# A change to a kernel

A Trainium2 kernel in Tile for eight cores. Each change is traced through the code before it is run; then its result is given, and at the end why.

## The inputs

From the reference program:

~~~python
kernel_name = 'mk_sandwich_d1_jaxref_r4_d6cbc8'
~~~

The reference program's inputs, by name, type and shape, before any split over the cores:

~~~text
L0_attn_x: bfloat16 [4, 1024, 256]
L0_attn_W_in: bfloat16 [512, 256]
L0_attn_conv_w: bfloat16 [256, 3]
L0_attn_W_x: bfloat16 [96, 256]
L0_attn_W_dt: bfloat16 [256, 64]
L0_attn_b_dt: bfloat16 [256]
L0_attn_A_log: bfloat16 [256, 16]
L0_attn_D_param: bfloat16 [256]
L0_attn_W_C: bfloat16 [256, 16]
L0_attn_W_out: bfloat16 [256, 256]
L0_ffn_gate_w: bfloat16 [8, 256]
L0_ffn_W1: bfloat16 [8, 256, 1024]
L0_ffn_b1: bfloat16 [8, 1024]
L0_ffn_W2: bfloat16 [8, 1024, 256]
L0_ffn_b2: bfloat16 [8, 256]
L0_ffn_sW1: bfloat16 [256, 1024]
L0_ffn_sb1: bfloat16 [1024]
L0_ffn_sW2: bfloat16 [1024, 256]
L0_ffn_sb2: bfloat16 [256]
~~~

## The kernel

This version passes the check below. Parts that the changes do not touch are left out, as marked.

~~~python
from concourse import mybir
import concourse.bass as bass
from concourse.replica_groups import get_hbm_peer, logical_to_physical_core_id
from concourse.kernels.custom_comms.operand import get_peer_info
from concourse.libnrt import PhysicalAddress
F32 = mybir.dt.float32
BF = mybir.dt.bfloat16
ALU = mybir.AluOpType
AF = mybir.ActivationFunctionType
POOL = mybir.EngineType.Pool
ENG = mybir.EngineType
T, D, N, R, H, F, E = 1024, 256, 16, 64, 256, 1024, 8
L = 512
NCH = T // L
HL = L // 2
TB = HL // 128
KS = 4
C = 96
EPS = 1e-5
DTEPS = 1e-5
def input_shard_spec():
    return {
        "L0_attn_x": (("core_a", "core_b"), None, None),
        "L0_attn_W_dt": ("hbm", None),
        "L0_attn_b_dt": ("hbm",),
        "L0_attn_A_log": ("hbm", None),
        "L0_attn_D_param": ("hbm",),
        "L0_attn_W_C": ("hbm", None),
    }
def rank_pa(arm, r):
    base = arm.logical - arm.logical % 8
    phys = logical_to_physical_core_id(base + r, arm.node_id_4)
    return PhysicalAddress.from_phys(phys % 128, node_id=arm.node_id_4)
def kernel(tc, ins, outs):
    nc = tc.nc
    from contextlib import ExitStack
    with ExitStack() as ctx:
        _body(ctx, tc, nc, ins, outs)
def _body(ctx, tc, nc, ins, outs):
    I = lambda n: ins["L0_attn_" + n]
    G = lambda n: ins["L0_ffn_" + n]
    V, S, P_, PE = nc.vector, nc.scalar, nc.gpsimd, nc.tensor
    cst = ctx.enter_context(tc.sbuf_pool(name="cst", bufs=1))
    drm = ctx.enter_context(tc.tile_pool(name="drm", bufs=1, space=bass.MemoryType.DRAM))
    wk = ctx.enter_context(tc.sbuf_pool(name="wk", bufs=2))
    ps = ctx.enter_context(tc.psum_pool(name="ps", bufs=1))
    def psum(tag, shape, dt=F32):
        return ps.tile(shape, dt, name=tag, tag=tag, bufs={"w": 4, "bx": 2, "ss": 1, "acc": 1}[tag])
# ... lines 49 to 51 left out
    xt = wk.tile([128, 8, D], BF, name="xt", tag="p4", bufs=4)
    xv = x.rearrange("(j p) d -> p j d", p=128)
    nc.sync.dma_start(out=xt[:, 0:3], in_=xv[:, 0:3])
    nc.scalar.dma_start(out=xt[:, 3:5], in_=xv[:, 3:5])
    win = cst.tile([128, 4, D], BF, name="win")
    Win = I("W_in")
    cw = cst.tile([128, 2, 3], BF, name="cw")
    wxd = cst.tile([64, D], BF, name="wxd")
    wxb = cst.tile([16, D], BF, name="wxb")
    wxc = cst.tile([16, D], BF, name="wxc")
    wdt = cst.tile([128, R], BF, name="wdt")
    wc = cst.tile([128, N], BF, name="wc")
    vec = cst.tile([128, 2], BF, name="vec")
    alog = cst.tile([128, N], BF, name="alog")
    gw = cst.tile([8, H], BF, name="gw")
    nc.sync.dma_start(out=cw[:], in_=I("conv_w").rearrange("(k p) j -> p k j", p=128))
    nc.scalar.dma_start(out=win[:], in_=Win.rearrange("(k p) d -> p k d", p=128))
    wout = cst.tile([128, 2, D], BF, name="wout")
    nc.scalar.dma_start(out=wout[:], in_=I("W_out").rearrange("(k p) d -> p k d", p=128))
    nc.scalar.dma_start(out=alog[:], in_=I("A_log")[:, :])
    nc.sync.dma_start(out=wdt[:], in_=I("W_dt")[:, :])
    nc.sync.dma_start(out=wc[:], in_=I("W_C")[:, :])
    nc.sync.dma_start(out=wxd[:], in_=I("W_x")[0:64, :])
    nc.scalar.dma_start(out=wxb[:], in_=I("W_x")[64:80, :])
    nc.sync.dma_start(out=wxc[:], in_=I("W_x")[80:96, :])
    nc.sync.dma_start(out=gw[:], in_=G("gate_w")[:, :])
    with nc.allow_non_contiguous_dma(reason="per-partition vectors"):
# ... lines 79 to 81 left out
    xres = cst.tile([128, NCH, TB, D], BF, name="xres")
# ... lines 83 to 86 left out
    yr = cst.tile([128, NCH, HL], BF, name="yr")
    b1 = cst.tile([8, E, 128], BF, name="b1")
    nc.sync.dma_start(out=b1[:], in_=G("b1").rearrange("e (k f) -> k e f", k=8))
    sb1 = cst.tile([8, 128], BF, name="sb1")
    nc.sync.dma_start(out=sb1[:], in_=G("sb1").rearrange("(k f) -> k f", k=8))
    b2 = cst.tile([8, H], BF, name="b2")
    nc.sync.dma_start(out=b2[0:8], in_=G("b2")[:, :])
    sb2 = cst.tile([1, H], BF, name="sb2")
    nc.sync.dma_start(out=sb2[:], in_=G("sb2").rearrange("(o f) -> o f", o=1))
    sw1 = cst.tile([128, 2, F], BF, name="sw1")
    nc.sync.dma_start(out=sw1[:], in_=G("sW1").rearrange("(k p) f -> p k f", p=128))
    sw2 = cst.tile([128, 8, H], BF, name="sw2")
    nc.sync.dma_start(out=sw2[:], in_=G("sW2").rearrange("(k p) f -> p k f", p=128))
    big = drm.tile([NCH, 128, 8, TB, D], BF, name="big")
    w1 = cst.tile([128, E, 2, F], BF, name="w1")
    w2 = cst.tile([128, E, 8, H], BF, name="w2")
    def load_experts(es, after=None):
        for e in es:
            for dst, src in ((w1[:, e], G("W1")[e].rearrange("(k p) f -> p k f", p=128)),
                             (w2[:, e], G("W2")[e].rearrange("(k p) f -> p k f", p=128))):
                d = nc.sync.dma_start(out=dst, in_=src)
                if after is not None:
                    tc.add_manual_dep(d.ins, after.ins.name,
                                      mybir.DependencyInfo(mybir.DependencyClass.Sync, mybir.DependencyReason.DATA),
                                      reason="keeps the queues free for the exchange")
    load_experts(range(4))
    ident = cst.tile([128, 128], BF, name="ident")
    xnT = wk.tile([128, 2, T + 2], BF, name="xnT", tag="xnT", bufs=1)
    mhalf = cst.tile([128, 8], F32, name="mhalf")
    one1 = cst.tile([128, 1], F32, name="one1")
    zr = cst.tile([1, 128], BF, name="zr")
    tri = cst.tile([128, 128], BF, name="tri")
    ones = cst.tile([128, 128], BF, name="ones")
    io = cst.tile([128, C], F32, name="io")
    iob = cst.tile([128, C], BF, name="iob")
    sl = cst.tile([128, N], BF, name="sl")
    mv = cst.tile([128, 8, 2], F32, name="mv")
    rs = cst.tile([128, 8], F32, name="rs")
    cwf = cst.tile([128, 2, 3], F32, name="cwf")
    dg = cst.tile([128, 2, 3, 128], BF, name="dg")
    wcv = wk.tile([128, 2, 2, 3, 128], BF, name="wcv", tag="Pm", bufs=1)
    wdtT = cst.tile([64, 128], BF, name="wdtT")
    wcT = cst.tile([16, 128], BF, name="wcT")
    wbg = cst.tile([128, 48], BF, name="wbg")
    wbT = wbg[:, 0:32].rearrange("p (k n) -> p k n", k=2)
    gT = wbg[:, 32:48].rearrange("p (k n) -> p k n", k=2)
    wdc = cst.tile([128, 2, 2, 128], BF, name="wdc")
    vecf = cst.tile([128, 2], F32, name="vecf")
    xs = cst.tile([128, 2, T], BF, name="xs")
    sp = cst.tile([128, T], F32, name="sp")
    sz = cst.tile([128, NCH, TB, D], BF, name="sz")
    wzT = cst.tile([128, 2, D], BF, name="wzT")
    woT = cst.tile([128, 2, D], BF, name="woT")
    gsn = cst.tile([128, 8], F32, name="gsn")
    bT = cst.tile([128, 72], F32, name="bT")
    sb1T = bT[:, 64:72]
    def ln_stats(in_ap, mv_ap):
        st = wk.tile([128, 6], F32, name="st", tag="st", bufs=8)
        V.bn_stats(out=st[:], in_=in_ap)
        V.bn_aggr(out=mv_ap, in_=st[:])
    def rstd(out_ap, var_ap, eps=EPS):
        w = out_ap.shape[1]
        ve = wk.tile([128, 8], F32, name="ve", tag="ve", bufs=4)
        P_.tensor_scalar(out=ve[:, 0:w], in0=var_ap, scalar1=eps, scalar2=None, op0=ALU.add)
        P_.tensor_tensor(out=out_ap, in0=ve[:, 0:w], in1=mhalf[:, 0:w], op=ALU.pow)
    def attn_xn(lo_, hi_):
        for j in range(lo_, hi_):
            V.tensor_scalar(out=xt[:, j], in0=xt[:, j], scalar1=mv[:, j, 0:1], scalar2=rs[:, j:j + 1],
                            op0=ALU.subtract, op1=ALU.mult)
    def attn_tr(lo_, hi_, copy=None):
        j = lo_
        while j < hi_:
            w = min(2, hi_ - j)
            pt = psum("w", [128, 2, 256])
            for hb in range(2):
                for i in range(w):
                    PE.matmul(pt[:, hb, i * 128:(i + 1) * 128], xt[:, j + i, hb * 128:(hb + 1) * 128], ident[:],
                              start=True, stop=True)
            (copy or S.copy)(xnT[:, :, 1 + j * 128:1 + (j + w) * 128], pt[:, :, 0:w * 128])
            j += w
    na = cst.tile([128, N], F32, name="na")
    nab = cst.tile([128, N], F32, name="nab")
    def xs_mm(pt, t0, w, k, lo_=0, hi_=6):
        for i in range(lo_, hi_):
            hb, j = i // 3, i % 3
            PE.matmul(pt, wcv[:, hb, k, j], xnT[:, hb, t0 + j:t0 + j + w], start=i == 0, stop=i == 5)
    def tanh_(pt, w=512):
        e_ = wk.tile([128, 512], F32, name="sil", tag="f2k", bufs=4)
        S.activation(e_[:, 0:w], pt, AF.Tanh)
        return e_[:, 0:w]
    def silu_mult(out, pt, e_):
        V.scalar_tensor_tensor(out=out, in0=e_, scalar=1.0, in1=pt, op0=ALU.add, op1=ALU.mult)
    def dt_mm(t0, w):
        pt = psum("w", [128, 512])
        for k in range(2):
            PE.matmul(pt[:, 0:w], wdc[:, k, 0], xs[:, k, t0:t0 + w], start=k == 0, stop=k == 1)
        return pt
    def sp_in(pt, w):
        m = wk.tile([128, 512], F32, name="spm", tag="f2k", bufs=4)
        V.tensor_scalar(out=m[:, 0:w], in0=pt[:, 0:w], scalar1=vecf[:, 0:1], scalar2=40.0, op0=ALU.add, op1=ALU.min)
        return m
    def sp_exp(m, w):
        S.activation(m[:, 0:w], m[:, 0:w], AF.Exp)
    def sp_ln(m, w):
        S.activation(m[:, 0:w], m[:, 0:w], AF.Ln, bias=one1[:])
    def sp_out(pt, m, t0, w):
        V.scalar_tensor_tensor(out=sp[:, t0:t0 + w], in0=pt[:, 0:w], scalar=vecf[:, 0:1], in1=m[:, 0:w], op0=ALU.add, op1=ALU.max)
    def tr_weight(src, dst, sc):
        pt = psum("bx", [128, 512])
        for hb in range(2):
            for k in range(2):
                PE.matmul(pt[:, hb * 256 + k * 128:hb * 256 + (k + 1) * 128], src(k, hb), ident[:], start=True, stop=True)
        return lambda: S.activation(dst[:], pt[:].rearrange("p (h e) -> p h e", h=2), AF.Copy, scale=sc)
    def z_mm(c):
        pt = psum("w", [128, 512])
        for tb in range(TB):
            for hb in range(2):
                PE.matmul(pt[:, tb * 256:(tb + 1) * 256],
                          xnT[:, hb, bass.ds(ph * HL + (1 + c * L + tb * 128), 128)],
                          wzT[:, hb], start=hb == 0, stop=hb == 1)
        return pt
    out_v = outs[0].rearrange("b (c h j p) d -> p b h c j d", c=NCH, h=2, p=128)
    out_w = outs[0].rearrange("b (c q p) d -> p b c q d", c=NCH, p=128)
    Ans = {}
    Us = {}
    G_ = [(0, n, 0, L // 2) for n in range(KS)] + [(0, n, L // 2, L) for n in range(KS)]
    G_ += [(0, n, 0, L) for n in range(KS, N)]
    S1 = len(G_)
    G_ += [(1, n, 0, L) for n in range(N)]
    def exps(lo_, hi_):
        for s in range(lo_, hi_):
            c, n, a, b = G_[s]
            if a == 0:
                Ans[c, n] = wk.tile([128, L], F32, name="An", tag="An", bufs=16)
            S.activation(Ans[c, n][:, a:b], sp[:, c * L + a:c * L + b], AF.Exp, bias=nab[:, n:n + 1], scale=na[:, n:n + 1])
    def prep_b(c, a=0, b=L):
        pt = psum("w", [128, 512])
        for q in range(a // 128, b // 128):
            for k in range(2):
                PE.matmul(pt[:, q * 16:(q + 1) * 16], xs[:, k, c * L + q * 128:c * L + (q + 1) * 128], wbT[:, k],
                          start=k == 0, stop=k == 1)
        return pt
    def prep_b2(c, pt, a=0, b=L):
        if a == 0:
            Us[c, "bt"] = wk.tile([128, L // 128, N], BF, name="bt", tag="bt", bufs=2)
        q0, q1 = a // 128, b // 128
        V.tensor_copy(Us[c, "bt"][:, q0:q1], pt[:, q0 * 16:q1 * 16].rearrange("p (q n) -> p q n", n=N))
    def prep_u(c, a=0, b=L):
        if a == 0:
            Us[c, "u"] = wk.tile([128, L], BF, name="u", tag="u", bufs=1)
            Us[c, "uT"] = wk.tile([128, L // 128, 128], BF, name="uT", tag="uT", bufs=2)
        u, uT = Us[c, "u"], Us[c, "uT"]
        V.scalar_tensor_tensor(out=u[:, a:b], in0=sp[:, c * L + a:c * L + b], scalar=DTEPS,
                               in1=xs[:, bass.ds(vh, 1), c * L + a:c * L + b].rearrange("p o t -> p (o t)"),
                               op0=ALU.add, op1=ALU.mult)
        pt = psum("w", [128, 512])
        for q in range(a // 128, b // 128):
            PE.matmul(pt[:, q * 128:(q + 1) * 128], u[:, q * 128:(q + 1) * 128], ident[:], start=True, stop=True)
        (V.tensor_copy if c == 0 else S.copy)(uT[:, a // 128:b // 128], pt[:, a:b].rearrange("p (q d) -> p q d", d=128))
    def prep_c(c):
        pt = psum("w", [128, 512])
        for k in range(2):
            PE.matmul(pt[:], wdc[:, k, 1], xs[:, k, c * L:(c + 1) * L], start=k == 0, stop=k == 1)
        cb = wk.tile([128, L], BF, name="cb", tag="cb", bufs=2)
        S.copy(cb[:], pt[:])
        Us[c, "cb"] = cb
    def diag(s):
        if ("dg", s) in Us or s >= len(G_):
            return
        c, n, a, b = G_[s]
        q0, q1 = a // 128, b // 128
        dgb = Us["dg", s] = wk.tile([128, L // 128, 128], BF, name="dgb", tag="dgb", bufs=4)
        P_.affine_select(out=dgb[:, q0:q1], in_=Us[c, "bt"][:, q0:q1, n:n + 1].to_broadcast([128, q1 - q0, 128]),
                         compare_op=ALU.is_equal, fill=0.0, base=0,
                         pattern=[[0, q1 - q0], [-1, 128]], channel_multiplier=1)
    def heat(pt, k):
        for _ in range(k):
            PE.matmul(pt[:], ident[:], xnT[:, 0, 0:512], start=True, stop=True)
    def bx_mm(s, hot=None):
        diag(s)
        c, n, a, b = G_[s]
        bx = Us["bx", s] = psum("bx", [128, L])
        heat(bx, 1 if hot is None else hot)
        for q in range(a // 128, b // 128):
            PE.matmul(bx[:, q * 128:(q + 1) * 128], Us[c, "uT"][:, q], Us["dg", s][:, q], start=True, stop=True)
    def ss_zero(ss):
        PE.matmul(ss[:], zr[:], ones[0:1, 0:1].to_broadcast([1, L]), start=True, stop=False)
    def scan_pe(s, ss, hot=None):
        c, n, a, b = G_[s]
        def acc():
            PE.matmul(ss[:, a:b], ident[:], Us.pop(("sn", s))[:, a:b], start=c == 1 and n == 0, stop=n == N - 1)
        if n == N - 1:
            acc()
        if s + 2 < len(G_):
            bx_mm(s + 2, hot)
        if n < N - 1:
            acc()
    def scan_dve(s):
        c, n, a, b = G_[s]
        sn = Us["sn", s] = wk.tile([128, L], BF, name="sn", tag="sn", bufs=3)
        Us["last"] = V.tensor_tensor_scan(out=sn[:, a:b], data0=Ans[c, n][:, a:b], data1=Us["bx", s][:, a:b],
                             initial=0.0 if c == 0 and a == 0 else sl[:, n:n + 1], op0=ALU.mult, op1=ALU.add)
        if c + 1 < NCH and b < L:
            P_.tensor_copy(sl[:, n:n + 1], sn[:, b - 1:b])
        if (s + 3 < len(G_)) and (G_[s + 3][0], "bt") in Us:
            diag(s + 3)
        if c + 1 < NCH and b == L:
            P_.tensor_copy(sl[:, n:n + 1], sn[:, b - 1:b])
    def scan_y(c, ss):
        cs = slice(c * L, (c + 1) * L)
        cb = Us[c, "cb"]
        t1 = wk.tile([128, L], F32, name="t1", tag="f2k", bufs=4)
        V.tensor_tensor(out=t1[:], in0=ss[:], in1=cb[:], op=ALU.mult)
        y = wk.tile([128, L], BF, name="y", tag="y", bufs=2)
        V.scalar_tensor_tensor(out=y[:], in0=xs[:, bass.ds(vh, 1), cs].rearrange("p o t -> p (o t)"), scalar=vecf[:, 1:2], in1=t1[:], op0=ALU.mult, op1=ALU.add)
        return y
    def route(c, y, st):
        x1 = wk.tile([128, TB, H], F32, name="x1", tag="x1", bufs=2)
        hi = wk.tile([128, TB, H], BF, name="hi", tag="hi", bufs=2)
        xh = wk.tile([128, TB, H], BF, name="xh", tag="xh", bufs=1)
        lo = wk.tile([128, TB, H], BF, name="lo", tag="lo", bufs=1)
        gt = wk.tile([128, TB, H], F32, name="gt", tag="f2k", bufs=4)
        mv1 = wk.tile([128, 2, TB, 2], F32, name="mv1", tag="mv1", bufs=2)
        rs1 = wk.tile([128, 2, TB], F32, name="rs1", tag="rs1", bufs=2)
        pt = psum("w", [128, 512])
        if c == 0:
            heat(pt, 4)
        for tb in range(TB):
            PE.matmul(pt[:, tb * 256:(tb + 1) * 256], y[:, bass.ds(ph * HL + tb * 128, 128)], woT[:, bass.ds(ph, 1)].rearrange("p o d -> p (o d)"), start=True, stop=False)
            PE.matmul(pt[:, tb * 256:(tb + 1) * 256], yr[:, c, tb * 128:(tb + 1) * 128], woT[:, bass.ds(1 - ph, 1)].rearrange("p o d -> p (o d)"), start=False, stop=True)
        yield "proj"
        V.tensor_tensor(out=gt[:], in0=pt[:].rearrange("p (j d) -> p j d", j=TB), in1=sz[:, c], op=ALU.mult)
        for tb in range(TB):
            ln_stats(gt[:, tb], mv1[:, 0, tb])
        rstd(rs1[:, 0], mv1[:, 0, :, 1])
        yield "ln1"
        for tb in range(TB):
            V.tensor_scalar(out=gt[:, tb], in0=gt[:, tb], scalar1=mv1[:, 0, tb, 0:1], scalar2=rs1[:, 0, tb:tb + 1],
                            op0=ALU.subtract, op1=ALU.mult)
        V.tensor_tensor(out=xh[:], in0=gt[:], in1=xres[:, c], op=ALU.add)
        V.tensor_tensor(out=x1[:], in0=gt[:], in1=xres[:, c], op=ALU.add)
        xT = wk.tile([128, 2, 2, HL], BF, name="xT", tag="xT", bufs=1)
        def transp(src, dst, hot=0):
            pt = psum("w", [128, 512])
            if c == 0:
                heat(pt, hot)
            for hb in range(2):
                for tb in range(TB):
                    o = hb * HL + tb * 128
                    PE.matmul(pt[:, o:o + 128], src[:, tb, hb * 128:(hb + 1) * 128], ident[:], start=True, stop=True)
            S.copy(dst, pt[:].rearrange("p (k t) -> p k t", k=2))
        transp(xh, xT[:, 0], 6)
        V.tensor_tensor(out=lo[:], in0=x1[:], in1=xh[:], op=ALU.subtract)
        yield "xh"
        transp(lo, xT[:, 1], 1)
        for tb in range(TB):
            ln_stats(x1[:, tb], mv1[:, 1, tb])
        rstd(rs1[:, 1], mv1[:, 1, :, 1])
        yield "lo"
        pl = psum("w", [128, 512])
# ... lines 347 to 353 left out
        lg = wk.tile([128, TB, E], F32, name="lg", tag="lg", bufs=2)
# ... lines 355 to 357 left out
        m8 = wk.tile([128, TB, 8], F32, name="m8", tag="m8", bufs=2)
        i8 = wk.tile([128, TB, 8], mybir.dt.uint16, name="i8", tag="i8", bufs=2)
# ... lines 360 to 362 left out
        mk = wk.tile([128, 2, TB, E], F32, name="mk", tag="mk", bufs=2)
        mb = wk.tile([128, TB, E], BF, name="mb", tag="mb", bufs=2)
        V.tensor_tensor(out=mk[:], in0=io[:, 0:8].unsqueeze(1).unsqueeze(1).to_broadcast([128, 2, TB, E]),
                        in1=i8[:, :, 0:2].rearrange("p j k -> p k j").unsqueeze(3).to_broadcast([128, 2, TB, E]), op=ALU.is_equal)
        V.tensor_tensor(out=mb[:], in0=mk[:, 0], in1=mk[:, 1], op=ALU.add)
# ... lines 368 to 380 left out
        hT = wk.tile([128, 2, HL], BF, name="hT", tag="hT", bufs=2)
        transp(hi, hT[:], 0)
        st["hT"] = hT
        big_ = wk.tile([128, TB, E], F32, name="big_", tag="big_", bufs=2)
        V.tensor_scalar(out=big_[:], in0=mb[:], scalar1=-1024.0, scalar2=1024.0, op0=ALU.mult, op1=ALU.add)
        pos = wk.tile([128, TB, E], F32, name="pos", tag="pos", bufs=2)
        V.tensor_tensor(out=pos[:], in0=pp[:, 0:TB * 8].rearrange("p (j e) -> p j e", e=E), in1=big_[:], op=ALU.add)
        Pm = wk.tile([128, TB, E, C], BF, name="Pm", tag="Pm", bufs=1)
        posb = wk.tile([128, TB, E], BF, name="posb", tag="posb", bufs=2)
# ... lines 390 to 395 left out
        xg = wk.tile([128, 2, E, C], BF, name="xg", tag="xg", bufs=2)
# ... lines 397 to 405 left out
        df = wk.tile([128, TB], F32, name="df", tag="df", bufs=2)
        V.tensor_tensor(out=df[:], in0=m8[:, :, 0], in1=m8[:, :, 1], op=ALU.subtract)
        V.tensor_tensor(out=df[:], in0=df[:], in1=rs1[:, 1], op=ALU.mult)
        wa = wk.tile([128, TB, 2], F32, name="wa", tag="wa", bufs=2)
        th = wk.tile([128, TB], F32, name="th", tag="th", bufs=2)
        S.activation(th[:], df[:], AF.Tanh, scale=0.5)
        V.tensor_scalar(out=wa[:, :, 0], in0=th[:], scalar1=0.5, scalar2=0.5, op0=ALU.mult, op1=ALU.add)
        V.tensor_scalar(out=wa[:, :, 1], in0=th[:], scalar1=-0.5, scalar2=0.5, op0=ALU.mult, op1=ALU.add)
        wt = wk.tile([128, TB, E], F32, name="wt", tag="wt", bufs=2)
        wtb = wk.tile([128, TB, E], BF, name="wtb", tag="wtb", bufs=2)
# ... lines 416 to 419 left out
        cmx = wk.tile([1, 1], mybir.dt.int32, name="cmx", tag="cmx", bufs=2)
        V.tensor_reduce(out=cmx[:], in_=pp[0:1, TB * 8:TB * 8 + 8], op=ALU.max, axis=mybir.AxisListType.X)
        st.update(x1=x1, xg=xg, Pm=Pm, wtb=wtb, hi=hi, posb=posb, cmx=cmx)
    def shared_units(c, st):
        u = []
        st["sg"] = sg = {}
        def w1u(f2):
            if f2 == 0:
                sg["t"] = wk.tile([128, 8, HL], BF, name="sg", tag="p4", bufs=4)
            pt = psum("w", [128, 512])
            for f in range(2):
                fb = 2 * f2 + f
                for hb in range(2):
                    PE.matmul(pt[:, f * HL:(f + 1) * HL], sw1[:, hb, fb * 128:(fb + 1) * 128], st["hT"][:, hb],
                              start=hb == 0, stop=hb == 1)
            for f in range(2):
                fb = 2 * f2 + f
                S.activation(sg["t"][:, fb], pt[:, f * HL:(f + 1) * HL], AF.Gelu, bias=sb1T[:, fb:fb + 1])
        def w2u(tb):
            if tb == 0:
                st["accp"] = psum("acc", [128, TB, H])
                PE.matmul(st["accp"][:], ones[0:1, :], sb2[:].unsqueeze(1).to_broadcast([1, TB, H]), start=True, stop=False)
            for fb in range(8):
                PE.matmul(st["accp"][:, tb], sg["t"][:, fb, tb * 128:(tb + 1) * 128], sw2[:, fb], start=False, stop=False)
        return ([(0.55, lambda f2=f2: w1u(f2)) for f2 in range(4)], [(1.1, lambda tb=tb: w2u(tb)) for tb in range(TB)])
    def expert_units(c, st):
        hgs, yss = {}, {}
        def slotw():
            pw = psum("w", [128, 512])
            for e in range(E):
                for tb in range(TB):
                    PE.matmul(pw[0:C, e * 8:e * 8 + 8], st["Pm"][:, tb, e], st["wtb"][:, tb, 0:8], start=tb == 0, stop=tb == TB - 1)
            ws = st["ws"] = wk.tile([C, E * 8], F32, name="ws", tag="ws", bufs=2)
            S.copy(ws[:], pw[0:C, 0:E * 8])
        def b2u():
            pw = psum("w", [128, 512])
            for tb in range(TB):
                PE.matmul(pw[0:8, tb * 128:(tb + 1) * 128], st["wtb"][:, tb], ident[:], start=True, stop=True)
            wtT = wk.tile([8, HL], BF, name="wtT", tag="wtT", bufs=2)
            S.copy(wtT[:], pw[0:8, 0:HL])
            st["wtT"] = wtT
        def smu(e2):
            if e2 == 0:
                st["Sm"] = wk.tile([C, E, HL], BF, name="Sm", tag="p4", bufs=4)
            pt = psum("w", [128, 512])
            for e in range(2):
                for tb in range(TB):
                    o = e * HL + tb * 128
                    PE.matmul(pt[0:C, o:o + 128], st["Pm"][:, tb, 2 * e2 + e], ident[:], start=True, stop=True)
            (S.copy if c == 0 else V.tensor_copy)(st["Sm"][:, 2 * e2:2 * e2 + 2], pt[0:C, :].rearrange("p (e t) -> p e t", e=2))
        def A(e, f4):
            if f4 == 0:
                hgs[e] = wk.tile([128, 8, C], BF, name="hg", tag="hg", bufs=2)
# ... lines 473 to 484 left out
            hp = wk.tile([128, 4, C], F32, name="hp", tag="f2k", bufs=4)
# ... lines 486 to 488 left out
        def B(e):
            py = psum("w", [128, 512])
            for fb in range(8):
                PE.matmul(py[0:C, 0:H], hgs[e][:, fb], w2[:, e, fb], start=fb == 0, stop=fb == 7)
            ys = yss[e] = wk.tile([C, H], BF, name="ys", tag="ys", bufs=2)
            S.activation(ys[:], py[0:C, 0:H], AF.Copy, scale=st["ws"][:, e * 9:e * 9 + 1])
        def Dm(e):
            for tb in range(TB):
                PE.matmul(st["accp"][:, tb], st["Sm"][:, e, tb * 128:(tb + 1) * 128], yss[e][:], start=False, stop=False)
# ... lines 498 to 509 left out
        def __init__(self):
            self.q = []
        def __call__(self, us):
            while self.q and us > 0.2:
                cost, fn = self.q.pop(0)
                fn()
                us -= cost
    def overflow(c, st):
        cnt = nc.values_load(st["cmx"][0:1, 0:1], min_val=0, max_val=HL)
        with tc.If(cnt > C, preferred_fallthrough_block=False):
            with tc.For_i(0, E) as e:
                for r in range(1, -(-HL // C)):
                    posr = wk.tile([128, TB], BF, name="posr", tag="posr", bufs=1)
                    V.tensor_scalar(out=posr[:].unsqueeze(2), in0=st["posb"][:, :, bass.ds(e, 1)], scalar1=float(-r * C), scalar2=None,
                                    op0=ALU.add)
                    Pr = wk.tile([128, TB, C], BF, name="Pr", tag="Pr", bufs=1)
# ... lines 526 to 532 left out
                    xr = wk.tile([128, 2, C], BF, name="xr", tag="xr", bufs=1)
# ... lines 534 to 539 left out
                    Sr = wk.tile([C, HL], BF, name="Sr", tag="Sr", bufs=1)
                    wr = wk.tile([C, 8], F32, name="wr", tag="wr", bufs=1)
                    V.tensor_copy(Sr[:], pt[0:C, 0:HL])
                    V.tensor_copy(wr[:], pt[0:C, HL:HL + 8])
                    wr1 = wk.tile([C, 1], F32, name="wr1", tag="wr1", bufs=1)
                    V.tensor_copy(wr1[:], wr[:, bass.ds(e, 1)])
                    hg = wk.tile([128, 8, C], BF, name="hg", tag="hg", bufs=2)
                    for f4 in range(2):
# ... lines 548 to 554 left out
                        hp = wk.tile([128, 4, C], F32, name="hp", tag="f2k", bufs=4)
# ... lines 556 to 562 left out
                    ys = wk.tile([C, H], BF, name="ys", tag="ys", bufs=2)
# ... lines 564 to 568 left out
    def final(c, st):
        x1, acc = st["x1"], [st["accp"][:, tb] for tb in range(TB)]
        mv2 = wk.tile([128, TB, 2], F32, name="mv2", tag="mv2", bufs=2)
        rs2 = wk.tile([128, TB], F32, name="rs2", tag="rs2", bufs=2)
        ob = wk.tile([128, TB, H], BF, name="ob", tag="ob", bufs=2)
        of = wk.tile([128, TB, H], F32, name="of", tag="f2k", bufs=4)
# ... lines 575 to 583 left out
    def exchange(cc, send_y, send_o):
        for arm in tc.SwitchCoreId([POOL], n=128):
# ... lines 586 to 592 left out
            if send_o is not None:
                c, ob = send_o
                sem = cc.sems[NCH + c]
                if r != 0:
                    p = get_peer_info(arm.pa, rank_pa(arm, 0))
                    cc.remote_dma(big[c, :, r], ob[:], remote_sem=sem, pid=p.peer_pid,
                                  routing_id=p.peer_routing_id, dma_engine_mask=p.peer_dma_mask)
                else:
                    tot = sum(bin(get_peer_info(rank_pa(arm, q), arm.pa).peer_dma_mask).count("1") for q in range(1, 8))
                    cc.wait_inc(sem, tot, acquire=[big[c, :, 1:]])
        if send_y is not None:
            cc.wait_inc(cc.sems[send_y[0]], 16, acquire=[yr[:, send_y[0]]])
    def final_last(c, st):
        x1, acc = st["x1"], [st["accp"][:, tb] for tb in range(TB)]
        mv2 = wk.tile([128, TB, 2], F32, name="mv2", tag="mv2", bufs=2)
        rs2 = wk.tile([128, TB], F32, name="rs2", tag="rs2", bufs=2)
        nb = wk.tile([128, 1], F32, name="nb", tag="nb", bufs=1)
        ob = st["ob"] = wk.tile([128, TB, H], BF, name="ob", tag="ob", bufs=2)
        of = wk.tile([128, TB, H], F32, name="of", tag="f2k", bufs=4)
        ln_stats(acc[0], mv2[:, 0])
        rstd(rs2[:, 0:1], mv2[:, 0:1, 1])
        ln_stats(acc[1], mv2[:, 1])
        rstd(rs2[:, 1:2], mv2[:, 1:2, 1])
        V.tensor_scalar(out=of[:, 0], in0=acc[0], scalar1=mv2[:, 0, 0:1], scalar2=rs2[:, 0:1], op0=ALU.subtract, op1=ALU.mult)
        V.tensor_tensor(out=ob[:, 0], in0=of[:, 0], in1=x1[:, 0], op=ALU.add)
        V.scalar_tensor_tensor(out=nb[:], in0=mv2[:, 1, 0:1], scalar=-1.0, in1=rs2[:, 1:2], op0=ALU.mult, op1=ALU.mult)
        S.activation(of[:, 1], acc[1], AF.Identity, bias=nb[:], scale=rs2[:, 1:2])
        yield
        V.tensor_tensor(out=ob[:, 1], in0=of[:, 1], in1=x1[:, 1], op=ALU.add)
    def send_block(cc, c, ob, tb):
        for arm in tc.SwitchCoreId([POOL], n=128):
            r = arm.logical % 8
            sem = cc.sems[NCH + c + tb]
            if r != 0:
                p = get_peer_info(arm.pa, rank_pa(arm, 0))
                cc.remote_dma(big[c, :, r, tb], ob[:, tb], remote_sem=sem, pid=p.peer_pid,
                              routing_id=p.peer_routing_id, dma_engine_mask=p.peer_dma_mask)
            else:
                tot = sum(bin(get_peer_info(rank_pa(arm, q), arm.pa).peer_dma_mask).count("1") for q in range(1, 8))
                cc.wait_inc(sem, tot, acquire=[big[c, :, 1:, tb]])
    def store_block(c, ob, tb):
        o = outs[0].rearrange("b (c h j p) d -> c j p b h d", c=NCH, h=2, p=128)[c, tb]
        v = big[c, :, :, tb].rearrange("p (b h) d -> p b h d", h=2)
        with tc.If(spid == 0):
            nc.sync.dma_start(out=o[:, 0, 0], in_=ob[:, tb])
            nc.sync.dma_start(out=o[:, :, 1], in_=v[:, :, 1])
            nc.sync.dma_start(out=o[:, 1:4, 0], in_=v[:, 1:4, 0])
    def store(c, ob):
        o = outs[0].rearrange("b (c q p) d -> c p b q d", c=NCH, p=128)[c]
        with tc.If(spid == 0):
            nc.sync.dma_start(out=o[:, 0, 0:TB], in_=ob[:])
            nc.sync.dma_start(out=o[:, 0, TB:], in_=big[c, :, 1])
            for b in range(1, 4):
                nc.sync.dma_start(out=o[:, b], in_=big[c, :, 2 * b:2 * b + 2].rearrange("p h j d -> p (h j) d"))
    with tc.manual_schedule(engines={ENG.PE, ENG.Activation, ENG.DVE, ENG.Pool}):
        warm = wk.tile([128, 512], BF, name="warm", tag="y", bufs=2)
        V.memset(warm[:], 0.5)
        vh = nc.vector.partition_id() % 2
        ph = nc.tensor.partition_id() % 2
        wps = psum("acc", [128, 512])
        def warmup(k):
            for i in range(k):
                PE.matmul(wps[:], warm[:, 0:128], warm[:], start=True, stop=True)
        warmup(12)
        P_.memset(ident[:], 1.0)
        P_.affine_select(out=ident[:], in_=ident[:], compare_op=ALU.is_equal, fill=0.0, base=0,
                         pattern=[[-1, 128]], channel_multiplier=1)
        P_.memset(xnT[:, :, 0:1], 0.0)
        P_.memset(xnT[:, :, T + 1:T + 2], 0.0)
        P_.memset(mhalf[:], -0.5)
        P_.memset(one1[:], 1.0)
        P_.memset(zr[:], 0.0)
        P_.memset(ones[:], 1.0)
        P_.memset(tri[:], 1.0)
        P_.affine_select(out=tri[:], in_=tri[:], compare_op=ALU.is_gt, fill=0.0, base=0,
                         pattern=[[1, 128]], channel_multiplier=-1)
        P_.iota(io[:], [[1, C]], base=0, channel_multiplier=0, allow_small_or_imprecise_dtypes=True)
        P_.tensor_copy(iob[:], io[:])
        S.preload_act_table_set("exp_and_others")
        S.activation(na[:], alog[:], AF.Exp)
        for j in range(3):
            ln_stats(xt[:, j], mv[:, j])
        rstd(rs[:, 0:3], mv[:, 0:3, 1])
        V.tensor_copy(cwf[:], cw[:])
        def wconv(k):
            for j in range(3):
                V.tensor_scalar(out=dg[:, k, j], in0=ident[:], scalar1=cwf[:, k, j:j + 1], scalar2=0.5, op0=ALU.mult, op1=ALU.mult)
        def wconv_mm(k):
            for hb in range(2):
                pt = psum("w", [128, 512])
                PE.matmul(pt[:, 0:384], win[:, k, hb * 128:(hb + 1) * 128], dg[:, k], start=True, stop=True)
                S.copy(wcv[:, hb, k], pt[:, 0:384].rearrange("p (j e) -> p j e", j=3))
        wconv(0)
        wconv(1)
        attn_xn(0, 3)
        ev_z = tr_weight(lambda k, hb: win[:, 2 + k, hb * 128:(hb + 1) * 128], wzT, 0.5)
        ev_o = tr_weight(lambda k, hb: wout[:, k, hb * 128:(hb + 1) * 128], woT, 1.0)
        wconv_mm(0)
        ln_stats(xt[:, 3], mv[:, 3])
        attn_tr(0, 2)
        attn_tr(2, 3, V.tensor_copy)
        ln_stats(xt[:, 4], mv[:, 4])
        rstd(rs[:, 3:5], mv[:, 3:5, 1])
        V.tensor_copy(vecf[:], vec[:])
        V.tensor_scalar(out=na[:], in0=na[:], scalar1=-1.0, scalar2=None, op0=ALU.mult)
        V.tensor_scalar(out=nab[:], in0=na[:], scalar1=DTEPS, scalar2=None, op0=ALU.mult)
        wconv_mm(1)
        ptw = psum("w", [128, 512])
        PE.matmul(ptw[0:64, 0:128], wdt[:], ident[:], start=True, stop=True)
        PE.matmul(ptw[0:16, 128:256], wc[:], ident[:], start=True, stop=True)
        PE.matmul(ptw[:, 256:272], wxb[:, 0:128], ident[0:16, 0:16], start=True, stop=True)
        PE.matmul(ptw[:, 272:288], wxb[:, 128:256], ident[0:16, 0:16], start=True, stop=True)
        PE.matmul(ptw[:, 288:296], gw[:, 0:128], ident[0:8, 0:8], start=True, stop=True)
        PE.matmul(ptw[:, 296:304], gw[:, 128:256], ident[0:8, 0:8], start=True, stop=True)
        S.copy(wdtT[:], ptw[0:64, 0:128])
        S.copy(wcT[:], ptw[0:16, 128:256])
        S.copy(wbg[:], ptw[:, 256:304])
        W2 = L // 2
        px, th0 = [], {}
        def conv0(q, k):
            if k == 0:
                px.append(psum("w", [128, 2, W2]))
            xs_mm(px[q][:, k], q * W2, W2, k)
            th0[q, k] = tanh_(px[q][:, k], W2)
        def silu0(q, k):
            silu_mult(xs[:, k, q * W2:(q + 1) * W2], px[q][:, k], th0[q, k])
        conv0(0, 0)
        attn_xn(3, 5)
        conv0(0, 1)
        silu0(0, 0)
        ptw = psum("w", [128, 512])
        for k in range(2):
            PE.matmul(ptw[:, k * 256:k * 256 + 128], wxd[:, k * 128:(k + 1) * 128], wdtT[:], start=True, stop=True)
            PE.matmul(ptw[:, k * 256 + 128:k * 256 + 256], wxc[:, k * 128:(k + 1) * 128], wcT[:], start=True, stop=True)
        attn_tr(3, 5)
        V.tensor_copy(wdc[:], ptw[:].rearrange("p (k j d) -> p k j d", k=2, j=2))
        silu0(0, 1)
        conv0(1, 0)
        pda = dt_mm(0, W2)
        pb = prep_b(0, 0, W2)
        conv0(1, 1)
        ma = sp_in(pda, W2)
        S.preload_act_table_set("natural_log_exp_and_others")
        sp_exp(ma, W2)
        sp_ln(ma, W2)
        prep_b2(0, pb, 0, W2)
        for s in range(2):
            diag(s)
        silu0(1, 0)
        silu0(1, 1)
        sp_out(pda, ma, 0, W2)
        prep_u(0, 0, W2)
        ev_z()
        ev_o()
        pdb = dt_mm(W2, W2)
        pb = prep_b(0, W2, L)
        mb_ = sp_in(pdb, W2)
        exps(0, 2)
        sp_exp(mb_, W2)
        exps(2, 3)
        sp_ln(mb_, W2)
        exps(3, 4)
        bx_mm(0, 0)
        bx_mm(1, 0)
        ss = psum("ss", [128, L])
        ss_zero(ss)
        for j in range(5, 8):
            ln_stats(xt[:, j], mv[:, j])
        rstd(rs[:, 5:8], mv[:, 5:8, 1])
        scan_dve(0)
        scan_pe(0, ss, 0)
        prep_b2(0, pb, W2, L)
        sp_out(pdb, mb_, W2, W2)
        scan_dve(1)
        scan_pe(1, ss, 0)
        prep_u(0, W2, L)
        exps(4, 6)
        scan_dve(2)
        scan_pe(2, ss, 0)
        attn_xn(5, 8)
        scan_dve(3)
        scan_pe(3, ss, 0)
        attn_tr(5, 8)
        exps(6, 10)
        xs1 = [psum("w", [128, 512]) for _ in range(2)]
        cc = None
        for s in range(4, S1):
            n = s - KS
            scan_dve(s)
            scan_pe(s, ss, 0 if n < 7 else 1)
            if n < 6:
                xs_mm(xs1[n // 3][:], L, L, n // 3, 2 * (n % 3), 2 * (n % 3) + 2)
            if n == 1:
                exps(10, 12)
            if n == 2:
                S.preload_act_table_set("exp_and_others")
                e0 = tanh_(xs1[0][:])
                exps(12, 13)
                pt = psum("w", [128, 512])
                PE.matmul(pt[:, 64:72], sb1[:], ident[0:8, 0:8], start=True, stop=True)
                for e in range(E):
                    PE.matmul(pt[:, e * 8:(e + 1) * 8], b1[:, e], ident[0:8, 0:8], start=True, stop=True)
                for hb in range(2):
                    PE.matmul(pt[:, 72:80], ones[:], gT[:, hb], start=hb == 0, stop=hb == 1)
                S.copy(bT[:], pt[:, 0:72])
                S.activation(gsn[:], pt[:, 72:80], AF.Copy, scale=-1.0)
            if n == 5:
                silu_mult(xs[:, 0, L:2 * L], xs1[0][:], e0)
                e1 = tanh_(xs1[1][:])
                ptz0 = z_mm(0)
                ez0 = tanh_(ptz0[:])
                S.preload_act_table_set("natural_log_exp_and_others")
                exps(13, 15)
            if n == 7:
                silu_mult(xs[:, 1, L:2 * L], xs1[1][:], e1)
                ptd = dt_mm(L, L)
                m1 = sp_in(ptd, L)
                sp_exp(m1, L)
                sp_ln(m1, L)
                exps(15, S1)
                ptb = prep_b(1)
            if n == 8:
                silu_mult(sz[:, 0], ptz0[:].rearrange("p (j d) -> p j d", j=TB), ez0.rearrange("p (j d) -> p j d", j=TB))
            if n == 9:
                sp_out(ptd, m1, L, L)
                prep_b2(1, ptb)
                prep_c(0)
            if n == 11:
                cc = ctx.enter_context(
                    tc.collective(replica_groups=[list(range(8))], shared_outs=[yr[:], big[:]], sems=2 * NCH + 1))
            if n == 12:
                prep_u(1)
                exps(S1, S1 + 6)
        y0 = scan_y(0, ss)
        diag(S1 + 3)
        exchange(cc, (0, y0), None)
        f0, f1 = {}, {}
        ss1 = psum("ss", [128, L])
        fill = Fill()
        pend = []
        nx = [0]
        def flush(hot=None):
            while pend:
                scan_pe(S1 + pend.pop(0), ss1, hot)
        def scans(k):
            for _ in range(k):
                if nx[0] < N:
                    scan_dve(S1 + nx[0])
                    pend.append(nx[0])
                    nx[0] += 1
        scans(1)
        load_experts(range(4, E), after=Us["last"])
        scans(1)
        exps(S1 + 6, S1 + 16)
        nsc = {"proj": 0, "ln1": 1, "xh": 0, "lo": 1, "mb": 0, "pm": 2}
        for lab in route(0, y0, f0):
            flush()
            scans(nsc[lab])
            if lab == "mb":
                S.preload_act_table_set("gelu_and_others")
        def units(c, st):
            u = expert_units(c, st)
            sa, sb = shared_units(c, st)
            pick = lambda o: [u[k] for k in o.split()]
            o = "S0 B0 A20 A21 S1 S2 S3 B1 D0"
            for e in range(3, E):
                o += " A%d0 A%d1 B%d D%d" % (e, e, e - 1, e - 2)
            return pick("A00 A01 W T A10 A11") + sa + sb + pick(o + " B7 D6 D7")
        fill.q = units(0, f0)
        fill(0.9)
        flush(0)
        while nx[0] < N:
# ... lines 865 to 867 left out
            if nx[0] == 9:
                prep_c(1)
                ptz1 = z_mm(1)
                ez1 = tanh_(ptz1[:])
            if nx[0] == 11:
                silu_mult(sz[:, 1], ptz1[:].rearrange("p (j d) -> p j d", j=TB), ez1.rearrange("p (j d) -> p j d", j=TB))
# ... lines 874 to 886 left out
        for _, fn in sa[0:2] + pick("A00 A01"):
# ... lines 888 to 899 left out
        for _ in fin:
# ... lines 901 to 906 left out
~~~

## The check

Each version is built for the chip and then run in the instruction-level simulator with its race detector on. The run must end, and the outputs must be finite and agree with the reference within bounds. A version can fail by a data race, a semaphore race, a deadlock, NaN or inf, wrong values, a read of memory that it has not written, or a refusal by the build. The simulator fills memory that was never written with NaN and refuses most reads of bytes that still belong to an earlier tile. Tile gives a tile its slot at its first write; tiles of one tag take their slots in the order in which the code first writes them, while other ready work may be reordered; a deadlock over slots is found when the kernel is built.

## Change 1, to the kernel above

~~~diff
--- before.py
+++ after.py
@@ -14,7 +14,7 @@
 NCH = T // L
 HL = L // 2
 TB = HL // 128
-KS = 4
+KS = 5
 C = 96
 EPS = 1e-5
 DTEPS = 1e-5
@@ -192,11 +192,11 @@
     def sp_out(pt, m, t0, w):
         V.scalar_tensor_tensor(out=sp[:, t0:t0 + w], in0=pt[:, 0:w], scalar=vecf[:, 0:1], in1=m[:, 0:w], op0=ALU.add, op1=ALU.max)
     def tr_weight(src, dst, sc):
-        pt = psum("bx", [128, 512])
+        pt = psum("w", [128, 512])
         for hb in range(2):
             for k in range(2):
                 PE.matmul(pt[:, hb * 256 + k * 128:hb * 256 + (k + 1) * 128], src(k, hb), ident[:], start=True, stop=True)
-        return lambda: S.activation(dst[:], pt[:].rearrange("p (h e) -> p h e", h=2), AF.Copy, scale=sc)
+        S.activation(dst[:], pt[:].rearrange("p (h e) -> p h e", h=2), AF.Copy, scale=sc)
     def z_mm(c):
         pt = psum("w", [128, 512])
         for tb in range(TB):
@@ -653,7 +653,7 @@
         def warmup(k):
             for i in range(k):
                 PE.matmul(wps[:], warm[:, 0:128], warm[:], start=True, stop=True)
-        warmup(12)
+        warmup(9)
         P_.memset(ident[:], 1.0)
         P_.affine_select(out=ident[:], in_=ident[:], compare_op=ALU.is_equal, fill=0.0, base=0,
                          pattern=[[-1, 128]], channel_multiplier=1)
@@ -685,106 +685,125 @@
         wconv(0)
         wconv(1)
         attn_xn(0, 3)
-        ev_z = tr_weight(lambda k, hb: win[:, 2 + k, hb * 128:(hb + 1) * 128], wzT, 0.5)
-        ev_o = tr_weight(lambda k, hb: wout[:, k, hb * 128:(hb + 1) * 128], woT, 1.0)
+        ptw = psum("ss", [128, 512])
+        PE.matmul(ptw[0:64, 0:128], wdt[:], ident[:], start=True, stop=True)
+        PE.matmul(ptw[0:16, 128:256], wc[:], ident[:], start=True, stop=True)
+        S.copy(wdtT[:], ptw[0:64, 0:128])
+        S.copy(wcT[:], ptw[0:16, 128:256])
         wconv_mm(0)
-        ln_stats(xt[:, 3], mv[:, 3])
+        warmup(1)
+        ptw = psum("ss", [128, 512])
+        for k in range(2):
+            PE.matmul(ptw[:, k * 256:k * 256 + 128], wxd[:, k * 128:(k + 1) * 128], wdtT[:], start=True, stop=True)
+            PE.matmul(ptw[:, k * 256 + 128:k * 256 + 256], wxc[:, k * 128:(k + 1) * 128], wcT[:], start=True, stop=True)
         attn_tr(0, 2)
         attn_tr(2, 3, V.tensor_copy)
-        ln_stats(xt[:, 4], mv[:, 4])
+        wconv_mm(1)
+        V.tensor_copy(wdc[:], ptw[:].rearrange("p (k j d) -> p k j d", k=2, j=2))
+        for j in range(3, 5):
+            ln_stats(xt[:, j], mv[:, j])
         rstd(rs[:, 3:5], mv[:, 3:5, 1])
         V.tensor_copy(vecf[:], vec[:])
         V.tensor_scalar(out=na[:], in0=na[:], scalar1=-1.0, scalar2=None, op0=ALU.mult)
         V.tensor_scalar(out=nab[:], in0=na[:], scalar1=DTEPS, scalar2=None, op0=ALU.mult)
-        wconv_mm(1)
-        ptw = psum("w", [128, 512])
-        PE.matmul(ptw[0:64, 0:128], wdt[:], ident[:], start=True, stop=True)
-        PE.matmul(ptw[0:16, 128:256], wc[:], ident[:], start=True, stop=True)
+        ptw = psum("acc", [128, 512])
+        for _ in range(3):
+            PE.matmul(ptw[:], warm[:, 0:128], warm[:], start=True, stop=True)
         PE.matmul(ptw[:, 256:272], wxb[:, 0:128], ident[0:16, 0:16], start=True, stop=True)
         PE.matmul(ptw[:, 272:288], wxb[:, 128:256], ident[0:16, 0:16], start=True, stop=True)
         PE.matmul(ptw[:, 288:296], gw[:, 0:128], ident[0:8, 0:8], start=True, stop=True)
         PE.matmul(ptw[:, 296:304], gw[:, 128:256], ident[0:8, 0:8], start=True, stop=True)
-        S.copy(wdtT[:], ptw[0:64, 0:128])
-        S.copy(wcT[:], ptw[0:16, 128:256])
+        W2 = L // 2
+        pa = [psum("bx", [128, 512]) for _ in range(2)]
+        ta = []
+        for k in range(2):
+            xs_mm(pa[k][:, 0:W2], 0, W2, k)
+            ta.append(tanh_(pa[k][:, 0:W2], W2))
         S.copy(wbg[:], ptw[:, 256:304])
-        W2 = L // 2
-        px, th0 = [], {}
-        def conv0(q, k):
-            if k == 0:
-                px.append(psum("w", [128, 2, W2]))
-            xs_mm(px[q][:, k], q * W2, W2, k)
-            th0[q, k] = tanh_(px[q][:, k], W2)
-        def silu0(q, k):
-            silu_mult(xs[:, k, q * W2:(q + 1) * W2], px[q][:, k], th0[q, k])
-        conv0(0, 0)
+        S.preload_act_table_set("natural_log_exp_and_others")
+        silu_mult(xs[:, 0, 0:W2], pa[0][:, 0:W2], ta[0])
         attn_xn(3, 5)
-        conv0(0, 1)
-        silu0(0, 0)
-        ptw = psum("w", [128, 512])
-        for k in range(2):
-            PE.matmul(ptw[:, k * 256:k * 256 + 128], wxd[:, k * 128:(k + 1) * 128], wdtT[:], start=True, stop=True)
-            PE.matmul(ptw[:, k * 256 + 128:k * 256 + 256], wxc[:, k * 128:(k + 1) * 128], wcT[:], start=True, stop=True)
-        attn_tr(3, 5)
-        V.tensor_copy(wdc[:], ptw[:].rearrange("p (k j d) -> p k j d", k=2, j=2))
-        silu0(0, 1)
-        conv0(1, 0)
+        silu_mult(xs[:, 1, 0:W2], pa[1][:, 0:W2], ta[1])
+        attn_tr(3, 5, V.tensor_copy)
         pda = dt_mm(0, W2)
         pb = prep_b(0, 0, W2)
-        conv0(1, 1)
         ma = sp_in(pda, W2)
-        S.preload_act_table_set("natural_log_exp_and_others")
         sp_exp(ma, W2)
         sp_ln(ma, W2)
         prep_b2(0, pb, 0, W2)
         for s in range(2):
             diag(s)
-        silu0(1, 0)
-        silu0(1, 1)
-        sp_out(pda, ma, 0, W2)
-        prep_u(0, 0, W2)
-        ev_z()
-        ev_o()
-        pdb = dt_mm(W2, W2)
-        pb = prep_b(0, W2, L)
-        mb_ = sp_in(pdb, W2)
-        exps(0, 2)
-        sp_exp(mb_, W2)
-        exps(2, 3)
-        sp_ln(mb_, W2)
-        exps(3, 4)
+        pbk, sg_ = [], []
+        for k in range(2):
+            pt = psum("w", [128, 512])
+            xs_mm(pt[:, 0:W2], W2, W2, k)
+            pbk.append(pt)
+            m = wk.tile([128, 512], F32, name="sgm", tag="f2k", bufs=4)
+            sg_.append(m)
+        ln_stats(xt[:, 5], mv[:, 5])
+        for k in range(2):
+            V.tensor_scalar(out=sg_[k][:, 0:W2], in0=pbk[k][:, 0:W2], scalar1=-20.0, scalar2=None, op0=ALU.max)
+            if k == 0:
+                sp_out(pda, ma, 0, W2)
+                prep_u(0, 0, W2)
+        for k in range(2):
+            S.activation(sg_[k][:, 0:W2], sg_[k][:, 0:W2], AF.Exp, scale=-2.0)
+        exps(0, 1)
+        for k in range(2):
+            S.activation(sg_[k][:, 0:W2], sg_[k][:, 0:W2], AF.Ln, bias=one1[:])
+        exps(1, 2)
+        for k in range(2):
+            S.activation(sg_[k][:, 0:W2], sg_[k][:, 0:W2], AF.Exp, scale=-1.0)
+        exps(2, 4)
         bx_mm(0, 0)
         bx_mm(1, 0)
         ss = psum("ss", [128, L])
         ss_zero(ss)
-        for j in range(5, 8):
-            ln_stats(xt[:, j], mv[:, j])
-        rstd(rs[:, 5:8], mv[:, 5:8, 1])
+        def silu_sg(k):
+            V.scalar_tensor_tensor(out=xs[:, k, W2:L], in0=pbk[k][:, 0:W2], scalar=2.0, in1=sg_[k][:, 0:W2], op0=ALU.mult, op1=ALU.mult)
         scan_dve(0)
         scan_pe(0, ss, 0)
+        silu_sg(0)
+        scan_dve(1)
+        scan_pe(1, ss, 0)
+        silu_sg(1)
+        pdb = dt_mm(W2, W2)
+        pb = prep_b(0, W2, L)
+        ln_stats(xt[:, 6], mv[:, 6])
+        mb_ = sp_in(pdb, W2)
+        sp_exp(mb_, W2)
+        sp_ln(mb_, W2)
+        exps(4, 5)
+        scan_dve(2)
+        scan_pe(2, ss, 0)
         prep_b2(0, pb, W2, L)
         sp_out(pdb, mb_, W2, W2)
-        scan_dve(1)
-        scan_pe(1, ss, 0)
         prep_u(0, W2, L)
-        exps(4, 6)
-        scan_dve(2)
-        scan_pe(2, ss, 0)
-        attn_xn(5, 8)
+        exps(5, 7)
         scan_dve(3)
         scan_pe(3, ss, 0)
+        ln_stats(xt[:, 7], mv[:, 7])
+        scan_dve(4)
+        scan_pe(4, ss, 0)
+        rstd(rs[:, 5:8], mv[:, 5:8, 1])
+        exps(7, 10)
+        tr_weight(lambda k, hb: win[:, 2 + k, hb * 128:(hb + 1) * 128], wzT, 0.5)
+        scan_dve(5)
+        scan_pe(5, ss, 0)
+        attn_xn(5, 8)
         attn_tr(5, 8)
-        exps(6, 10)
         xs1 = [psum("w", [128, 512]) for _ in range(2)]
         cc = None
-        for s in range(4, S1):
+        for s in range(6, S1):
             n = s - KS
             scan_dve(s)
             scan_pe(s, ss, 0 if n < 7 else 1)
-            if n < 6:
-                xs_mm(xs1[n // 3][:], L, L, n // 3, 2 * (n % 3), 2 * (n % 3) + 2)
+            p = s - 6
+            if p < 6:
+                xs_mm(xs1[p // 3][:], L, L, p // 3, 2 * (p % 3), 2 * (p % 3) + 2)
             if n == 1:
                 exps(10, 12)
-            if n == 2:
+            if n == 3:
                 S.preload_act_table_set("exp_and_others")
                 e0 = tanh_(xs1[0][:])
                 exps(12, 13)
@@ -811,6 +830,8 @@
                 sp_ln(m1, L)
                 exps(15, S1)
                 ptb = prep_b(1)
+            if n == 6:
+                tr_weight(lambda k, hb: wout[:, k, hb * 128:(hb + 1) * 128], woT, 1.0)
             if n == 8:
                 silu_mult(sz[:, 0], ptz0[:].rearrange("p (j d) -> p j d", j=TB), ez0.rearrange("p (j d) -> p j d", j=TB))
             if n == 9:
~~~

### Trace

**Step 1. Hunks, in order.**
- `KS` goes 4 → 5: it alters `G_`, `S1` and every `n = s - KS`.
- `tr_weight` uses PSUM tag "w" and evacuates at once on ScalarE.
- `warmup(12)` → `warmup(9)`, on the "acc" bank.
- Start of the schedule: `wdtT`/`wcT` and the `wdc` products go through tag "ss"; `wbg` goes through "acc"; the first conv half goes through two "bx" tiles; the second half goes through "w" with a sigmoid built from Exp/Ln/Exp in tag "f2k"; the scans are reordered, and second-half `prep_b2` now follows `scan_pe(2)`.
- The main loop starts at 6, with `p = s - 6` pacing `xs_mm`; the `n == 2` block moves to `n == 3`.
- `n == 6` gains the `woT` transposition.

**Step 2. The scan list.** With `KS = 5`, `G_[0..4]` is (0, 0..4, 0, 256), `G_[5..9]` is (0, 0..4, 256, 512), and `G_[10..20]` is (0, 5..15, 0, 512). `S1` is 5+5+11 = 21. Scans 0 to 5 are explicit and the loop covers 6 to 20, so `n` runs 1 to 15. No scan is skipped, and no block tests `n == 0`.

**Step 3. PSUM "ss", "acc" and "bx".** Could a single-slot tag be rewritten before its last reader? The first "ss" tile is read by the two `S.copy` calls before the second is written; the second is read by `V.tensor_copy(wdc[:], ...)` before `ss_zero(ss)`. In "acc", `warmup(1)` writes `wps` before the new `ptw` is first written, and `wbg` copies columns 256:304, all of them overwritten by the small matmuls with `start=True`. The "bx" tiles `pa` are last read by the two `silu_mult` calls, ahead of `bx_mm(0, 0)`. Program order supplies each release, so no cycle appears here.

**Step 4. PSUM "w", four slots.** Before the second half, `pda`, `pb` and the two `pbk` are live. The next first write is in `prep_u(0, 0, W2)`, after `sp_out(pda, ...)` frees `pda`. `pdb` and the second `pb` follow both `silu_sg` calls. In the loop the first writes are `xs1[0]` (n=1), the `bT` tile (n=3), `xs1[1]` (n=4), `ptz0` (n=5), `woT` (n=6), `ptd` and `ptb` (n=7), and the tiles of `prep_c(0)` (n=9) and `prep_u(1)` (n=12). `xs1[0]` is last read at n=5 and `xs1[1]` by `silu_mult` at n=7, ahead of `ptd`. Four slots suffice.

**Step 5. "f2k", four slots.** First writes run `ta0, ta1, ma, sgm0, sgm1, mb_`. `sgm1` takes `ta0`'s slot, and `ta0` was read by the first `silu_mult`. `mb_` takes `ta1`'s. Both are free by then.

**Step 6. Conv inputs.** The first half reads `xnT` columns 0 to 257, that is, the zero column and tokens 0 to 256; `attn_tr(0, 2)` and `attn_tr(2, 3, ...)` have written tokens 0 to 383. The second half reads up to column 513, token 512, covered by `attn_tr(3, 5, ...)`. The new sigmoid is exp(-ln(1+exp(-2h))), times 2h. With h half the conv, that equals (1+tanh h)·h, so the algebra holds; the clamp at -20 changes only negligible values.

**Step 7. The diagonals for the second half.** `bt` is one tile of [128, 4, 16]. `prep_b2(0, pb, 0, W2)` writes q 0:2, and q 2:4 is written only by `prep_b2(0, pb, W2, L)`. Does any `diag` read q 2:4 earlier? `scan_dve(s)` contains `if (s + 3 < len(G_)) and (G_[s + 3][0], "bt") in Us: diag(s + 3)`.
- The key (0, "bt") exists as soon as the first half is prepared, so the guard does not distinguish halves.
- `scan_dve(0)` calls `diag(3)`, a first half, reading q 0:2. This is written.
- `scan_dve(1)` calls `diag(4)`, which with `KS = 5` is still a first half.
- `scan_dve(2)` calls `diag(5)`. `G_[5]` is (0, 0, 256, 512), so q0 = 2, q1 = 4, and `P_.affine_select` reads `Us[c, "bt"][:, 2:4, 0:1]`.

The new text orders `scan_dve(2)`, `scan_pe(2, ss, 0)`, then `prep_b2(0, pb, W2, L)`. The read is therefore traced before the only writer, and Tile's dependencies make the later write wait for the read, not the reverse. Pool is under `manual_schedule`, so nothing moves it.

In the old order the first second-half index was 4, reached from `scan_dve(1)`, which stood after that `prep_b2`. Moving `KS` by one bought one scan, but `prep_b2` moved by two.

**Step 8. What those bytes hold.** Tag "bt" has two slots. The chunk-0 tile is the first of its tag, and no printed line writes its q 2:4 before `scan_dve(2)`. The bytes are unwritten, which the simulator represents as NaN. The diagonal for `dgb[:, 2:4]` reads them. `diag(5)` is not repeated, because `("dg", 5)` is then in `Us`; `bx_mm(5)` in `scan_pe(3)` multiplies with that tile. The fault is met on every schedule.

**Step 9. The tanh of the second chunk.** `p = s - 6 = n - 1`. `xs1[0]` gets terms 0–1, 2–3, 4–5 at n = 1, 2, 3, and `e0` at n=3 follows them. `xs1[1]` gets them at n = 4, 5, 6. But the unchanged `n == 5` block still does `e1 = tanh_(xs1[1][:])`, when only terms 0 to 3 of six are issued. The PSUM page of the Trainium skill says the hardware allows a synchronised read of a partial sum, so on a chip this gives finite but wrong tanh values. `silu_mult` at n=7 then combines them with the complete sum. This is a second, certain fault, later in the run.

**Step 10. Remaining places.** `wzT` is written by `tr_weight` before scan 5, ahead of `z_mm(0)`; `woT` is written at n=6, ahead of `route`. `An` slices: `exps(4, 5)` precedes scan 4, `exps(5, 7)` precedes scans 5 and 6, and `exps(7, 10)` precedes the rest of the halves. `exps(10, 12)` at n=1 precedes scan 10. The omitted bodies do not bear on Steps 7 or 9.

**Step 11. Weighing.** Step 7 comes first: Pool reads the second half of `bt` before anything writes it. Step 9 would be a second fault later. The forecast is a failure as a read of never-written memory, with NaN as its nearest alternative name.

Verdict before the run: it reads memory that it has not written, or goes out of bounds (chance of passing: 2 in 100).

### Result

The version read memory that it had not written, or went out of bounds.

~~~text
concourse.bass_interp.WorkerFailure: Worker process crashed during simulation: 1 (exit code 1), 2 (exit code 1), 3 (exit code 1), 4 (exit code 1), 5 (exit code 1), 6 (exit code 1), 7 (exit code 1), 8 (exit code 1)
Worker 1 raised RuntimeError: Attempt to read data for sbuf tensor bt_340 (id: 68) accessed memory that's uninitialized
(The other workers' errors are in this exception's `raised`, and on stderr.)
~~~

## Trying a fix

Step 7 found it. `bt_340` is the chunk-0 `bt` tile: `scan_dve(2)` calls `diag(5)`, whose `q` 2:4 only the later `prep_b2(0, pb, W2, L)` writes. The repair puts that write before scan 2. Step 9's early `tanh_(xs1[1][:])` is mended by moving its block to `n == 6`.

~~~diff
--- before.py
+++ after.py
@@ -775,7 +775,7 @@
         sp_ln(mb_, W2)
         exps(4, 5)
+        prep_b2(0, pb, W2, L)
         scan_dve(2)
         scan_pe(2, ss, 0)
-        prep_b2(0, pb, W2, L)
         sp_out(pdb, mb_, W2, W2)
         prep_u(0, W2, L)
@@ -816,5 +816,5 @@
                 S.copy(bT[:], pt[:, 0:72])
                 S.activation(gsn[:], pt[:, 72:80], AF.Copy, scale=-1.0)
-            if n == 5:
+            if n == 6:
                 silu_mult(xs[:, 0, L:2 * L], xs1[0][:], e0)
                 e1 = tanh_(xs1[1][:])
~~~

`diag(5)` now follows both writes of `bt`, and `e1` follows all six terms. At `n == 6` tag "w" holds at most `xs1[0]`, `xs1[1]`, `ptz0` and the `woT` tile, four slots; `xs1[0]` is freed before `ptd`. Tag "f2k" holds `e0`, `e1`, `ez0`, then `m1`, also four. `exps(13, 15)` still precedes scan 13. What remains is a fault hidden in left-out lines or the new sigmoid's error, so a pass is likely. Chance of passing: 86 in 100.

The patched version passed the check.

The patched version passed the check, so both edits hold together; neither was run alone, nor was it run on a chip. The patch cures both faults. On DVE, scan 2 now queues behind a copy that waits for `prep_b(0, W2, L)`, and `z_mm(0)`, both tanh calls and `exps(13, 15)` come one trip later. The guard in `scan_dve` still tests only that `bt` exists, so another reorder could break it again.

## Why change 1 failed

The deciding rule is the check's own: a version can fail by a read of memory that it has not written, and the run refused such a read. Tile orders conflicting accesses to a tile as the code traces them, so outside a run-time loop a writer traced after its reader cannot supply the bytes.

Before the change, the first second-half scan was index 4, reached from `scan_dve(1)`, which stood after `prep_b2(0, pb, W2, L)`. The order alone protected the read, since the guard does not tell the halves apart.

The second fault, which no run met alone, has its own rule: a value read from an accumulation is final only after its last term. Before the change, trips 3, 4 and 5 issued the six terms of `xs1[1]`, two in each, so all six stood before the `n == 5` block.

A chip would be harmed too, by the code's order: the diagonal is built from leftover bytes and `if ("dg", s) in Us` keeps it from being rebuilt (not run).

The trace in hindsight. The forecast was right. Step 7 decided it, and Step 8 adds that `diag(5)` is not repeated. The message confirms the tensor.

Step 9's second fault was not reached in the failing run: the first stopped it earlier. The patched version moves the whole block to `n == 6`, after that trip's `xs_mm`, and passes; no run isolates that fault.

Step 10 set the left-out lines aside; the finding does not rest on them.

To carry over. When a change alters a split count such as `KS` or moves the writer of one half of a tile, run each look-ahead call such as `diag(s + 3)` by hand and check that its guard, or the order of the code, covers the exact slice read, not merely the tile's existence. When the pacing of accumulation terms shifts, check that each reader of the finished sum still comes after its last term.
